# A change to a kernel

A Trainium2 kernel in raw Bass. Each change is traced through the code before it is run; then its result is given, and at the end why.

## The inputs

From the reference program:

~~~python
kernel_name = 'mk_adaln_d2_jaxref_r8_8c1278'
~~~

The reference program's inputs, by name, type and shape:

~~~text
L0_attn_x: float32 [8, 256, 128]
L0_attn_W_dkv: float32 [128, 32]
L0_attn_W_uk: float32 [32, 512]
L0_attn_W_uv: float32 [32, 512]
L0_attn_W_dq: float32 [128, 64]
L0_attn_W_uq: float32 [64, 512]
L0_attn_W_qr: float32 [64, 256]
L0_attn_W_kr: float32 [128, 32]
L0_attn_W_out: float32 [512, 128]
L0_attn_idx_wq: float32 [128, 256]
L0_attn_idx_wk: float32 [128, 64]
L0_attn_idx_w: float32 [4]
L0_attn_raw_delta: float32 [16]
L0_ffn_wqkv: float32 [2, 128, 1536]
L0_ffn_q_scale: float32 [2, 64]
L0_ffn_k_scale: float32 [2, 64]
L0_ffn_wo: float32 [2, 512, 128]
L0_ffn_ln_g: float32 [2, 128]
L0_ffn_ln_b: float32 [2, 128]
L0_ffn_w1: float32 [2, 128, 682]
L0_ffn_b1: float32 [2, 682]
L0_ffn_w2: float32 [2, 341, 128]
L0_ffn_b2: float32 [2, 128]
L0_c: float32 [8, 128]
L0_wmod: float32 [128, 768]
L1_attn_W_qkv: float32 [384, 128]
L1_attn_b_qkv: float32 [384]
L1_attn_W_out: float32 [128, 128]
L1_attn_b_out: float32 [128]
L1_ffn_gate_w: float32 [16, 128]
L1_ffn_expert_bias: float32 [16]
L1_ffn_w_gate: float32 [16, 128, 128]
L1_ffn_w_up: float32 [16, 128, 128]
L1_ffn_w_down: float32 [16, 128, 128]
L1_ffn_shared_gate_w: float32 [128, 128]
L1_ffn_shared_up_w: float32 [128, 128]
L1_ffn_shared_down_w: float32 [128, 128]
L1_c: float32 [8, 128]
L1_wmod: float32 [128, 768]
~~~

## The kernel

This version passes the check below. Parts that the changes do not touch are left out, as marked.

~~~python
import collections
import math
from contextlib import ExitStack
import numpy as np
import concourse.bass as bass
from concourse import mybir
F32 = mybir.dt.float32
BF16 = mybir.dt.bfloat16
U32 = mybir.dt.uint32
ALU = mybir.AluOpType
ACT = mybir.ActivationFunctionType
AX = mybir.AxisListType
P = 128
B, L, D = 8, 256, 128
NS = 2
ROUNDS = B // NS
NT = L // P
H, DH, DR, DC, DQ = 8, 64, 32, 32, 64
IH = 4
LW, RANKS = 64, 32
GT = L - LW
GP = 4
NG = GT // GP
GF = DC + 2 * DR
WIN = 64
HID = 341
HC = [128, 128, 85]
E1, TOPK = 16, 8
H1, D1, HR = 16, 8, 16
WMAX = 192
# ... lines 31 to 42 left out
def shape_constants():
# ... lines 44 to 54 left out
    one = np.ones((DC, RANKS))
# ... lines 56 to 75 left out
    c["mask_w"] = np.where(np.concatenate([ok0, ok1], 1), 0, MASKED).astype(f)
    s0, s1 = np.arange(LW + RANKS)[None, :], np.arange(WMAX)[None, :]
    m0 = np.where(s0 < LW, np.where(s0 <= i - LW, 0, EXCLUDED), np.where(s0 > i, FORWARD, EXCLUDED))
    m0[:LW] = 0
    m1 = np.where(s1 <= i + P - LW, 0, EXCLUDED)
    c["mask_i"] = np.concatenate([m0, m1], 1).astype(f)
# ... lines 82 to 88 stand in the diff
SLOTS = ([("F0", 1.2), ("N0a", 1.2), ("N0b", 2.0), ("F1", 3.5), ("F2", 2.2), ("F3", 2.5), ("F4", 2.8), ("F5", 2.8),
          ("F6", 2.8), ("F7", 2.8), ("F8", 4.0), ("F9", 5.0), ("F10", 4.0),
          ("G0", 2.5), ("G1", 2.6), ("G2", 2.6), ("G3", 3.0), ("G4", 2.6), ("G5", 3.5), ("G6", 3.5), ("G7", 3.0),
          ("A0", 3.0), ("A1", 4.0), ("A2", 4.0), ("A3", 4.0), ("A4", 4.0), ("A5", 2.5), ("A6", 4.0), ("A7", 2.5), ("A8", 2.5),
# ... lines 93 to 151 left out
    "expert_act": ["route_exp", "x_res", "e_silu", "e_silu", "e_silu"] + ["e_tmp", "e_silu", "e_silu"] * 3 + ["e_tmp"],
    "expert_dve": ["comb_ready", "e_hidden"] + ["e_sum", "e_hidden", "e_hidden"] * 4 + ["e_sum"],
# ... lines 154 to 160 stand in the diff
    def __init__(self, sig, s):
        self.sig, self.s, self.r, self.sent = sig, s, 0, collections.Counter()
    def at(self, name, n, r=None):
        r = self.r if r is None else r
        if name in ALONE:
            return self.sig(f"{name}{self.s}"), ALONE[name] * r + n
        group = IN_ORDER[GROUP[name]]
        if n == 0:
            r, n = r - 1, group.count(name)
        places = [i + 1 for i, other in enumerate(group) if other == name]
        return self.sig(f"{GROUP[name]}{self.s}"), len(group) * r + places[n - 1]
    def one(self, name):
        if name in ALONE:
            return self.sig(f"{name}{self.s}"), 1
        group = IN_ORDER[GROUP[name]]
        assert group[self.sent[GROUP[name]] % len(group)] == name, name
        self.sent[GROUP[name]] += 1
        return self.sig(f"{GROUP[name]}{self.s}"), 1
class Steps:
    def __init__(self, eng, sem):
        self.eng, self.sem, self.n = eng, sem, 0
    def mark(self, ins):
        ins.then_inc(self.sem, 1)
        self.n += 1
        return self.n
    def wait(self, n=None):
        self.eng.wait_ge(self.sem, self.n if n is None else n)
    def link(self, ins):
        self.mark(ins)
        self.wait()
ARENA = 12320
class Views:
    def __init__(self, base):
        def part(first, n, rows=P):
            return base[0:rows, first:first + n]
        def three(first, a, n, rows=P):
            return part(first, a * n, rows).rearrange("p (a n) -> p a n", a=a)
        def four(first, a, c, n, rows=P):
# ... lines 199 to 207 stand in the diff
        self.kv_rem = [three(2720 + 192 * i, NT, GF) for i in range(2)]
        self.irel = part(3104, 1024)
        self.q_tmp = [part(3104 + 256 * i, 256) for i in range(4)]
        self.qi = part(4128, 768)
        self.qb = three(4128, H, GF)
        self.cqT = part(4896, L, DQ)
        self.iscore = [part(5152, LW + RANKS), part(5152 + LW + RANKS, WMAX)]
        self.top8 = three(5440, NT, RANKS)
        self.topi = part(5504, NT * RANKS).bitcast(U32).rearrange("p (k n) -> p k n", k=NT)
        self.topb = part(5568, NT * RANKS // 2).bitcast(BF16).rearrange("p (k n) -> p k n", k=NT)
        self.qa = three(5600, H, DC + DR)
        self.gathT = three(3104, NG, DC)
        self.gsc = three(4640, 3, 512)
        self.pdiag = four(4640, NG, GP, H)
# ... lines 222 to 228 stand in the diff
        self.PTa = [part(2176, 768), part(7712, 768)]
        self.kT, self.qT = three(1536, 4, L), three(2560, 4, L)
        self.v = three(3584, 2, 512)
        self.v_mid = three(4608, 4, DH, LW)
        self.own = [part(5120 + 1024 * k, 1024) for k in range(2)]
# ... lines 234 to 254 left out
def program(nc, A, out, idx_scratch, score_scratch):
    ctx = ExitStack()
    with ctx:
# ... lines 258 to 260 left out
        def sig(name):
            if name not in sems:
                sems[name] = ctx.enter_context(nc.semaphore(name))
            return sems[name]
# ... lines 265 to 280 left out
        ident = packed("ident")
        mask_i = packed("mask_i")
        source = packed("source")
        cT = packed("cT")
        w_kv = packed("w_kv")
# ... lines 286 to 292 left out
        ln_gb = packed("ln_gb")
        w1 = weight("w1", [P, 2, 2 * HID], late_loads)
        b1 = packed("b1")
# ... lines 296 to 317 left out
        hot = [hot_ring[:, 0, :], hot_ring[:, 1, :], idxb[:, 0:LW * RANKS], idxb[:, LW * RANKS:2 * LW * RANKS]]
# ... lines 319 to 345 left out
        still = mean_mat[:, :].bitcast(BF16)
# ... lines 347 to 350 left out
        ropeC = sb("ropeC", [P, 6, DR])
        ropeS = sb("ropeS", [P, 6, DR])
# ... lines 353 to 365 left out
        ps = ctx.enter_context(nc.psum_tensor("ps", [P, 8, 512], F32))
        def cols(k):
            return slice(P * k, P * k + P)
        def keys(T):
            return P if T == 0 else WMAX
# ... lines 371 to 382 left out
        def sync_stream(sp, s):
# ... lines 384 to 386 left out
            for r in range(ROUNDS):
                b = NS * r + s
                of.r = r
                for name, _ in SLOTS:
# ... lines 391 to 397 left out
                    if name == "F9":
                        last = before_in_gather(s, r)
                        if last is not None:
                            sp.wait_ge(*Signals(sig, last[0]).at("gather_mm", 12, last[1]))
                        sp.wait_ge(*at("idx_saved", 32))
# ... lines 403 to 406 left out
                    if name in ("G3", "G5", "G7"):
                        n = ("G3", "G5", "G7").index(name)
                        sp.wait_ge(*at("gsc_ready", n + 1))
                        to = score_scratch[s, n, :].rearrange("(m q c) -> q m c", q=4, c=512)
                        for q in range(4):
                            sp.dma_start(to[q], m.gsc[32 * q:32 * q + 32, n, :]).then_inc(sig(f"gsc_saved{s}"), 16)
                    if name in ("G4", "G6", "A0"):
                        n = ("G4", "G6", "A0").index(name)
                        T, p0 = (0, LW) if n == 0 else (1, LW * (n - 1))
                        sp.wait_ge(*at("gsc_saved", 64 * (n + 1)))
                        if n == 0 and r > 0:
                            sp.wait_ge(*at("y_stored", 0))
# ... lines 419 to 432 stand in the diff
                        sp.dma_start(m.x_tok, src).then_inc(sig(f"x_loaded{s}"), 16)
                    if name == "E6":
                        sp.wait_ge(*at("y_ready", 1))
                        sp.dma_start(out[b, :, :].rearrange("(t p) d -> p t d", p=P), m.y).then_inc(sig(f"y_stored{s}"), 16)
                    yield name
        @block.sync
        def _(sp):
            sp.dma_start(delta_row, A["raw_delta"].to_broadcast([P, DR // 2])).then_inc(sig("delta_loaded"), 16)
            sp.dma_start(delta_col, A["delta_col"]).then_inc(sig("delta_loaded"), 16)
            for dst, src in packed_loads:
                sp.dma_start(dst, src).then_inc(sig("packed_loaded"), 16)
            sp.dma_start(mem[0].x_tok, A["x"][0, :, :].rearrange("(t p) d -> p t d", p=P)).then_inc(sig("x_loaded0"), 16)
            sp.dma_start(wmod, A["wmod"]).then_inc(sig("wmod_loaded"), 16)
            for dst, src in absorb_loads:
                sp.dma_start(dst, src).then_inc(sig("absorb_loaded"), 16)
            sp.dma_start(mem[1].x_tok, A["x"][1, :, :].rearrange("(t p) d -> p t d", p=P)).then_inc(sig("x_loaded1"), 16)
            for dst, src in table_rows:
                n = dst.shape[-1] if len(dst.shape) == 2 else dst.shape[1] * dst.shape[2]
                flat = dst if len(dst.shape) == 2 else dst.rearrange("p a n -> p (a n)")
                sp.dma_start(flat, src.to_broadcast([P, n])).then_inc(sig("table_loaded"), 16)
            for dst, src in table_loads:
                sp.dma_start(dst, src).then_inc(sig("table_loaded"), 16)
            for dst, src in late_loads:
                sp.dma_start(dst, src).then_inc(sig("late_loaded"), 16)
# ... lines 457 to 461 left out
        def tensor_stream(pe, s):
# ... lines 463 to 470 left out
            def ln_center(n, src):
                mm(bank[1][:, 0:L], center_mat[:, :], src, start=True, stop=True).then_inc(*one("ln_center"))
# ... lines 473 to 476 left out
            def gather(p):
                n = p // 2
                if p == 0:
                    pe.wait_ge(*at("kv_split", 5))
# ... lines 481 to 484 left out
                if p == 0:
                    keep_busy(bank[0][:, 0:L])
# ... lines 487 to 498 stand in the diff
                keep_busy(bank[2][:, 0:L])
                pe.wait_ge(*at("gath_evac", 4 * n + 4))
                for blk in range(4):
                    for q in range(4):
                        t = 64 * n + 16 * q + 4 * blk
                        c0 = RANKS * (t - 64 * n)
# ... lines 505 to 513 left out
            def att_scores(u):
# ... lines 515 to 518 left out
                else:
                    pe.wait_ge(*at("u_bias", u))
                for i in range(2):
                    for j in range(2):
                        rows_ = slice(DH * j, DH * j + DH)
# ... lines 524 to 526 left out
            def turn_probs(g, u, probs, tail):
# ... lines 528 to 531 left out
                pe.wait_ge(*at("u_prob", 4 * g + u + 1))
# ... lines 533 to 547 left out
            def att_values(u):
                T, PT = u // 2, m.PTa[u % 2]
                values_wait(0, u)
                for h in range(4):
                    lat = m.kvsrc[:, 0, 0:DC] if T == 0 else m.ckv_b
                    last = mm(bank[3][32 * h:32 * h + 32, 0:P], lat, PT[:, cols(h)], start=True, stop=(T == 0))
                if T == 1:
                    for h in range(4):
                        rows_ = slice(64 * (h % 2), 64 * (h % 2) + 64)
# ... lines 557 to 562 stand in the diff
                if u > 0:
                    pe.wait_ge(*at("u_bias", 4 * l + u + 4))
                for i in range(2):
                    for j in range(2):
                        rows_ = slice(DH * j, DH * j + DH)
                        last = mm(bank[j][:, n * i:n * i + n], m.qT[rows_, 2 * half + i, cols(T)],
                                  m.kT[rows_, 2 * half + i, key_cols(T)], start=True, stop=True)
                last.then_inc(*one("u_mm"))
# ... lines 571 to 573 left out
            def win_values(l, u):
# ... lines 575 to 581 left out
                if T == 1:
                    for i in range(2):
                        for j in range(2):
                            h = 4 * half + 2 * i + j
                            rows_ = slice(DH * j, DH * j + DH)
                            mid = m.v_mid[:, h // 2, :] if j == 0 else m.v[rows_, 0, DH * h:DH * h + DH]
# ... lines 588 to 593 stand in the diff
                        .then_inc(*one("qk_mm"))
            def values(l, c):
                mm(bank[c], m.sh[:, cols(c)], wqkv[:, l, 1024:], start=True, stop=True).then_inc(*one("v_mm"))
            def turn_queries(l, k, to):
                keep_busy(bank[to][:, 0:L])
# ... lines 599 to 627 left out
            def expert_ups(i):
                for j, e in enumerate(experts_of(i)):
                    to = bank[1] if i == 0 else bank[2 + j // 2]
# ... lines 631 to 646 left out
            for r in range(ROUNDS):
# ... lines 648 to 666 left out
                keep_busy(bank[0][:, 0:L])
                pe.wait_ge(*at("ln_out", 1))
# ... lines 669 to 678 stand in the diff
                mm(bank[3][:, 0:L], w_qi[:, P:], m.hT, start=True, stop=True)
                mm(bank[3][0:DQ, L:], w_dq[:, :], m.hT, start=True, stop=True).then_inc(*one("a_proj"))
# ... lines 681 to 683 left out
                for T in range(2):
                    n, c0 = (LW, 0) if T == 0 else (WMAX, P)
                    for i in range(2):
                        for j in range(2):
                            rows_ = slice(DH * j, DH * j + DH)
# ... lines 689 to 695 left out
                mm(bank[3], m.cqT[:, cols(0)], w_q2[:, :], start=True, stop=True).then_inc(*one("q2_mm"))
# ... lines 697 to 705 left out
                mm(bank[3], m.cqT[:, cols(1)], w_q2[:, :], start=True, stop=True).then_inc(*one("q2_mm"))
# ... lines 707 to 723 left out
                for i in range(6):
                    if i < 4:
                        if i == 0:
# ... lines 727 to 732 stand in the diff
                        u = i - 1
                        turn_probs(0, u, m.probs_a[u // 2][:, 4 * (u % 2):4 * (u % 2) + 4, 0:P], m.tail_a[u % 2])
                    yield f"A{i}"
# ... lines 736 to 745 stand in the diff
                last.then_inc(*one("a_out"))
                yield "A6"
                keep_busy(bank[3][:, 0:L])
                pe.wait_ge(*at("pdiag_ready", 1))
                for j in range(NG):
# ... lines 751 to 758 left out
                for h in range(H):
                    for q in range(4):
                        rows_ = slice(32 * q, 32 * q + 32)
# ... lines 762 to 769 left out
                for l in range(2):
                    if r == 0 and l == 0:
                        pe.wait_ge(sig("late_loaded"), 16 * len(late_loads))
# ... lines 773 to 779 stand in the diff
                    pe.wait_ge(*at("qk_squared", 4 * l + 2))
                    values(l, 0)
# ... lines 782 to 825 left out
                    for c in range(3):
                        n, c0 = HC[c], P * c
                        to = bank[0][:, L * c:L * c + L] if c < 2 else bank[1][0:n, 0:L]
# ... lines 829 to 831 left out
                    for c in range(3):
                        n, c0 = HC[c], P * c
                        to = bank[3][:, L * c:L * c + L] if c < 2 else bank[2][0:n, 0:L]
# ... lines 835 to 861 left out
                for v in range(4):
                    G, T = v // 2, v % 2
# ... lines 864 to 870 left out
                    for j in range(2):
                        for q in range(4):
                            rows_ = slice(32 * q, 32 * q + 32)
# ... lines 874 to 892 left out
                for v in range(4):
# ... lines 894 to 903 left out
                    for j in range(2):
                        for q in range(4):
                            rows_ = slice(32 * q, 32 * q + 32)
# ... lines 907 to 986 left out
        def scalar_stream(act, st, s):
# ... lines 988 to 990 left out
            def copy(dst, src):
                return act.activation(dst, src, ACT.Copy)
# ... lines 993 to 995 left out
            def ln_rstd(n):
# ... lines 997 to 1000 left out
            def split_copy(i, src, n):
                if n > 0:
                    act.wait_ge(*at("kv_split", n))
                copy(m.kv_part[i], src).then_inc(*one("kv_split"))
# ... lines 1005 to 1021 left out
            def queries_out(k):
                act.wait_ge(*at("q_turned", k + 1))
                copy(m.qaT[:, :, cols(k)], bank[0].rearrange("p (i n) -> p i n", i=4)).then_inc(*one("qa_copied"))
                t0, t1, p0 = (0, LW, LW) if k == 0 else (LW, GT, 0)
                for i in range(2):
                    src = bank[1 + i][0:GF, :].rearrange("p (h t) -> p t h", h=4)[:, p0:P, :]
# ... lines 1028 to 1045 left out
            def values_out(l, c):
                act.wait_ge(*at("v_mm", 2 * l + c + 1))
                copy(m.v[:, c, :], bank[c]).then_inc(*one("v_copied"))
            def middle_values_out():
                even = bank[0][LW:P, :].rearrange("p (i j n) -> p i j n", j=2, n=DH)[:, :, 0, :]
                copy(m.v_mid, even).then_inc(*one("v_copied"))
            def rescale(l, k):
# ... lines 1053 to 1055 left out
                act.activation(rs[s][:, k, :], rs[s][:, k, :], ACT.Exp, scale=-0.5, bias=shift_col[:, :]).then_inc(*one("rs_ready"))
            def queries_turned(l, k, at_):
                act.wait_ge(*at("q_turn", 2 * l + k + 1))
                copy(m.qT[:, :, cols(k)], bank[at_].rearrange("p (i n) -> p i n", i=4)).then_inc(*one("q_copied"))
            def keys_turned(l, k, at_):
                act.wait_ge(*at("k_turn", 2 * l + k + 1))
                copy(m.kT[:, :, cols(k)], bank[at_].rearrange("p (i n) -> p i n", i=4)).then_inc(*one("k_copied"))
            for r in range(ROUNDS):
# ... lines 1064 to 1066 left out
                copy(m.xT, bank[0][:, 0:L]).then_inc(*one("xT_copied"))
# ... lines 1068 to 1070 left out
                ln_rstd(0)
                yield "N0b"
# ... lines 1073 to 1079 stand in the diff
                copy(m.qi[:, 512:768], bank[3][:, 0:L]).then_inc(*one("a_copied"))
                act.wait_ge(*at("kr_abs", 1))
                st.link(act.activation(m.kr_abs, m.kr_abs, ACT.Exp, scale=-1.0))
                act.activation(m.kr_abs, m.kr_abs, ACT.Ln, bias=one_col[:, :]).then_inc(*one("kr_log"))
                copy(m.cqT, bank[3][0:DQ, L:]).then_inc(*one("a_copied"))
                yield "F1"
                act.wait_ge(*at("iscore_mm", 1))
                for j in range(2):
# ... lines 1088 to 1094 stand in the diff
                query_parts(0)
                yield "F4"
                split_copy(1, m.kv_rem[0], 2)
# ... lines 1098 to 1110 left out
                        gathered_out(p // 2 - 1)
                    yield f"G{p + 1}"
# ... lines 1113 to 1118 stand in the diff
                        copy(m.oTa[:, u % 2, cols(u // 2)], bank[3][:, 0:P]).then_inc(*one("u_out"))
                    if i < 4:
                        T, half = i // 2, i % 2
                        table(act, LN_AND_EXP)
                        act.wait_ge(*at("u_bias", i + 1))
                        for h in range(4):
                            probs = m.probs_a[T][:, 4 * half + h, :]
                            ins = act.activation(probs, probs, ACT.Exp, bias=nb[s][:, i, h:h + 1], scale=SCALE_A,
                                                 accum_out=ls[s][:, i, h:h + 1])
                        ins.then_inc(*one("u_exp"))
# ... lines 1129 to 1140 stand in the diff
                yield "A7"
                yield "A8"
                ln_square(1)
                yield "N1a"
                ln_rstd(1)
                yield "N1b"
                for l in range(2):
# ... lines 1148 to 1163 left out
                    for i in range(6):
# ... lines 1165 to 1173 left out
                        if i < 4:
# ... lines 1175 to 1177 left out
                            act.wait_ge(*at("u_bias", 4 * l + i + 5))
# ... lines 1179 to 1183 left out
                            ins.then_inc(*one("u_exp"))
# ... lines 1185 to 1187 left out
                    yield f"M0.{l}"
                    ln_square(2 + l)
# ... lines 1190 to 1195 stand in the diff
                        if c != 1:
                            act.wait_ge(*at("f_g", 2 * l + 1 + c // 2))
                        src = bank[0][:, L * c:L * c + L] if c < 2 else bank[1][0:n, 0:L]
                        ins = act.activation(m.gelu[0:n, c, :], src, ACT.Gelu, bias=b1[0:n, l, 1, c:c + 1])
# ... lines 1200 to 1213 left out
                src = bank[3][:, 0:L].rearrange("p (c e j d) -> p c e j d", c=NT, e=8, j=2)
# ... lines 1215 to 1301 left out
        def vector_stream(dve, st, s):
# ... lines 1303 to 1305 left out
            def ln_scaled(n, dst, scale, bias):
                dve.wait_ge(*at("ln_rstd", n + 1))
                st.link(dve.tensor_tensor(dst, bank[1][:, 0:L], m.rstd, ALU.mult))
                dve.tensor_scalar(dst, dst, scale, bias, ALU.mult, ALU.add).then_inc(*one("ln_out"))
# ... lines 1310 to 1314 left out
            def normed(g, u, probs, tail):
# ... lines 1316 to 1319 left out
                ins = dve.tensor_tensor(part, part, bc(rl[s][:, u, :], 2, P), ALU.mult)
                if u >= 2:
                    rest = probs[:, :, P:WMAX] if g == 0 else probs[:, :, 0:first]
                    ins = dve.tensor_tensor(tail.rearrange("p (h n) -> p h n", h=4), rest,
                                            bc(rl[s][:, u, :], 2, WMAX - P), ALU.mult)
                if g == 0:
                    part = probs[:, :, keys(u // 2):]
                    ins = dve.tensor_tensor(part, part, bc(rl[s][:, u, :], 2, RANKS), ALU.mult)
# ... lines 1328 to 1355 left out
            def expert_sum(g):
                if g == 0:
                    dve.wait_ge(*at("e_down", 1))
                    dve.tensor_copy(m.y, bank[2][:, 0:L].rearrange("p (k n) -> p k n", k=NT)).then_inc(*one("e_sum"))
# ... lines 1360 to 1363 left out
                for j in range(2):
                    if j == 1:
                        st.wait()
                    for k in range(NT):
                        e = 4 * g - 4 + j
                        ins = dve.scalar_tensor_tensor(m.y[:, k, :], bank[2][:, 256 * j + P * k:256 * j + P * k + P],
# ... lines 1370 to 1373 left out
            for r in range(ROUNDS):
                of.r = r
                b = NS * r + s
                yield "F0"
                yield "N0a"
# ... lines 1379 to 1400 stand in the diff
                done = [None, None]
                st.mark(dve.tensor_copy(m.iscore[0][:, LW:], mask_i[:, LW:LW + RANKS]))
                for h in range(IH):
                    for T in range(2):
                        n = LW if T == 0 else WMAX
                        first = 512 * (h % 2) + (LW * (h // 2) if T == 0 else P + WMAX * (h // 2))
                        iv = m.iscore[T][:, 0:n]
                        add = mask_i[:, (LW + RANKS) * T:(LW + RANKS) * T + n] if h == 0 else iv
                        if h > 0:
                            st.wait(done[T])
                        ins = dve.scalar_tensor_tensor(iv, m.irel[:, first:first + n], idx_w[:, h:h + 1], add, ALU.mult, ALU.add)
# ... lines 1412 to 1440 left out
                for p in range(6):
                    if p == 0:
# ... lines 1443 to 1445 left out
                        dve.tensor_scalar(hot[3], idxb[:, 2 * piece:], source[:, 1:2], None, ALU.is_equal)\
# ... lines 1447 to 1449 left out
                            dve.wait_ge(*Signals(sig, last[0]).at("gathT_mm", 3, last[1]))
                    if p == 4:
# ... lines 1452 to 1458 stand in the diff
                    yield f"G{p + 1}"
                yield "G7"
                for i in range(6):
                    if 0 < i < 5:
                        T, half = (i - 1) // 2, (i - 1) % 2
                        normed(0, i - 1, m.probs_a[T][:, 4 * half:4 * half + 4, :], m.tail_a[half])
                    if i < 4:
# ... lines 1466 to 1472 left out
                        dve.wait_ge(*at("u_mm", i + 1))
                        maxima(i, n, probs, mask_a_bf[:, P * T:P * T + n], lambda h: mx_gathered[s][:, i, h:h + 1])
                        dve.tensor_scalar(nb[s][:, i, :], mx[s][:, i, :], -SCALE_A, None, ALU.mult).then_inc(*one("u_bias"))
# ... lines 1476 to 1486 left out
                for q in range(4):
                    ins = dve.scalar_tensor_tensor(xl[:, q], bank[q][:, 0:48].rearrange("p (j t) -> p j t", t=GP),
                                                   modT[:, 2, b:b + 1], xl[:, q], ALU.mult, ALU.add)
                ins.then_inc(*one("x_updated"))
                yield "A8"
                yield "N1a"
                modulated(1, m.fT, 4)
# ... lines 1494 to 1499 stand in the diff
                    square_sums(l, 0)
                    rotated(l, 1)
# ... lines 1502 to 1506 left out
                    for i in range(6):
# ... lines 1508 to 1511 left out
                        if i < 4:
                            dve.wait_ge(*at("u_mm", 4 * l + i + 5))
# ... lines 1514 to 1517 left out
                            dve.scalar_tensor_tensor(nb[s][:, i, :], mx[s][:, i, :], -1.0, cqs[s][:, i // 2, 4 * (i % 2):4 * (i % 2) + 4],
                                                     ALU.mult, ALU.mult).then_inc(*one("u_bias"))
# ... lines 1520 to 1522 left out
                    dve.wait_ge(*at("f_o", l + 1))
                    st.link(dve.tensor_tensor(m.fT, bank[0][:, 0:L], m.fT, ALU.add))
# ... lines 1525 to 1532 stand in the diff
                            dve.wait_ge(*at("f_a", 2 * l + 1 + c // 2))
                            dve.wait_ge(*at("f_gelu", 2 * l + 1 + c // 2))
                        src = bank[3][:, L * c:L * c + L] if c < 2 else bank[2][0:n, 0:L]
                        ins = dve.scalar_tensor_tensor(m.hh[0:n, c, :], src, b1[0:n, l, 0, c:c + 1], m.gelu[0:n, c, :],
                                                       ALU.add, ALU.mult)
# ... lines 1538 to 1557 left out
                for v in range(4):
                    G, T = v // 2, v % 2
# ... lines 1560 to 1562 left out
                    for half in range(2):
                        src = ps[:, 4 * s + 2 * half:4 * s + 2 * half + 2, :].rearrange("p q (j n) -> p q j n", j=2)
                        to = mx1[s][:, T, 8 * G + 4 * half:8 * G + 4 * half + 4].rearrange("p (q j) -> p q j", j=2)
                        st.mark(dve.tensor_reduce(to, src, AX.X, ALU.max))
                    st.wait()
                    to = m.mneg[:, T, G, :].rearrange("p (h n) -> p h n", n=HR)[:, :, D1]
# ... lines 1569 to 1571 left out
                for G in range(2):
                    for j in range(2):
                        to = m.q_own[:, G, j, :]
                        ins = dve.scalar_tensor_tensor(to, bank[0][:, L * G:L * G + L], own_head[:, j:j + 1], to, ALU.mult, ALU.add)
# ... lines 1576 to 1622 left out
        def _(dve):
# ... lines 1624 to 1679 left out
            def other_tables():
# ... lines 1681 to 1685 left out
                for l in range(2):
                    for T in range(2):
                        ins = dve.tensor_tensor(xtab[:, l, T, :], xpos[:, T, :], qk_scale[:, l, :], ALU.mult)
# ... lines 1689 to 1701 left out
        def pool_stream(pool, st, s):
# ... lines 1703 to 1705 left out
            def rope(k):
# ... lines 1707 to 1712 left out
                for i, dsts in ((0, (m.qa[:, :, DC:],)), (1, (m.qb[:, :, DC:2 * DC], m.qb[:, :, 2 * DC:]))):
# ... lines 1714 to 1717 left out
                    for dst in dsts:
                        ins = pool.tensor_tensor(dst, v8(q_c), v8(q_s), ALU.add)
# ... lines 1720 to 1722 left out
            def added(l, k):
                for j in range(2):
                    own, turned = m.own[k][:, 512 * j:512 * j + 512], m.turned[k][:, 512 * j:512 * j + 512]
                    pool.wait_ge(*at("qk_parts", 4 * l + 2 * k + j + 1))
                    ins = pool.tensor_tensor(own, own, turned, ALU.add)
# ... lines 1728 to 1731 left out
            def refined(l, k):
# ... lines 1733 to 1738 left out
                pool.tensor_scalar(cqs[s][:, k, :], g[:, 0:H], 8.0, None, ALU.mult).then_inc(*one("rs_final"))
            def normed_keys(l, k):
                own = m.own[k][:, 512:].rearrange("p (h n) -> p h n", h=H)
                pool.tensor_tensor(own, own, bc(rs[s][:, k, H:], 2, DH), ALU.mult).then_inc(*one("k_ready"))
            for r in range(ROUNDS):
                of.r = r
# ... lines 1745 to 1751 stand in the diff
                pool.tensor_tensor(m.kv_rem[1], m.kv_rem[0], m.kv_part[1], ALU.subtract).then_inc(*one("kv_split"))
                yield "F5"
                yield "F6"
                yield "F7"
                rope(1)
# ... lines 1757 to 1763 left out
                pool.memset(m.probs_a[0][0:LW, :, P:], MASKED).then_inc(*one("late_masked"))
                for i in range(8):
                    yield f"G{i}"
                for i in range(6):
                    if i == 5:
                        pool.wait_ge(*at("gsc_saved", 192))
                        pool.memset(m.pdiag, 0.0).then_inc(*one("pdiag_zero"))
# ... lines 1771 to 1833 left out
def lay_out(a):
# ... lines 1835 to 1852 left out
    qs, ks = n["L0_ffn_q_scale"], n["L0_ffn_k_scale"]
# ... lines 1854 to 1867 left out
    bias = n["L1_attn_b_qkv"].reshape(H1, 3, D1)
# ... lines 1869 to 1903 left out
~~~

## The check

Each version is built for the chip and then run in the instruction-level simulator with its race detector on. The run must end, and the outputs must be finite and agree with the reference within bounds. A version can fail by a data race, a semaphore race, a deadlock, NaN or inf, wrong values, a read of memory that it has not written, or a refusal by the build. The simulator fills memory that was never written with NaN and refuses most reads of bytes that still belong to an earlier tile.

## Change 1, to the kernel above

~~~diff
--- before.py
+++ after.py
@@ -82,7 +82,7 @@
     c["own_head"] = (np.arange(P)[:, None] // HR % 2 == np.arange(2)[None, :]).astype(f)
     row = np.arange(P)
     c["sum_rows"] = ((row[:, None] % HR == D1) & (row[:, None] // HR == row[None, :] // HR)).astype(f)
-    c["source"] = (np.arange(P)[:, None] + np.array([[0, P]])).astype(f)
+    c["source"] = np.stack([np.arange(P), P + np.arange(P) % LW], 1).astype(f)
     return c
 LAYER = [("Q0", 3.5), ("Q1", 4.0), ("Q2", 3.5), ("Q3", 4.0), ("Q4", 2.5),
          ("W0", 2.5), ("W1", 3.3), ("W2", 3.3), ("W3", 3.5), ("W4", 3.0), ("W5", 2.0), ("M0", 2.2)]
@@ -154,7 +154,7 @@
 }
 GROUP = {name: group for group, names in IN_ORDER.items() for name in names}
 ALONE = {"x_loaded": 16, "kv_split": 5, "q_ready": 2, "idx_saved": 32, "idx_part0": 16, "idx_part1": 16, "idx_part2": 16, "gsc_saved": 192, "gsc_back0": 64,
-         "gsc_back1": 128, "xg_loaded": 192, "ln_out": 6, "u_mm": 12, "u_bias": 12, "u_exp": 12, "u_prob": 12,
+         "gsc_back1": 128, "ln_out": 6, "u_mm": 12, "u_bias": 12, "u_exp": 12, "u_prob": 12,
          "u_turned": 18, "u_pt_act": 12, "u_pt_dve": 6, "u_pv": 12, "u_out": 12, "x_own": 2, "e_pool": 4, "y_ready": 1,
          "y_stored": 16}
 class Signals:
@@ -199,9 +199,9 @@
             return part(first, a * c * n, rows).rearrange("p (a c n) -> p a c n", a=a, c=c)
         self.xT, self.fT, self.sh = (part(L * i, L) for i in range(3))
         self.sq, self.rstd, self.hT = (part(L * i, L) for i in range(3, 6))
-        self.kvsrc = three(1536, NT, GF)
-        self.ckv_b, self.ckv_c = part(1728, DC), part(1760, DC)
-        self.kr_abs, self.kr_raw = three(1792, NT, DR), three(1856, NT, DR)
+        self.kvsrc = three(1536, NT + 1, GF)
+        self.ckv_b, self.ckv_c = part(1824, DC), part(1856, DC)
+        self.kr_abs, self.kr_raw = three(11552, NT + 1, DR), three(11648, NT + 1, DR)
         self.kaT = part(1920, L)
         self.ka = four(2176, NT, 2, DC + DR)
         self.kv_part = [part(2432 + 96 * i, 96).bitcast(BF16).rearrange("p (k n) -> p k n", k=NT) for i in range(3)]
@@ -222,7 +222,6 @@
         self.qaT = three(6176, 4, L)
         self.qbT = three(7200, GT, H, GF)
         self.oTa = three(7200, 2, L)
-        self.xg = three(768, 3, P)
         self.og = four(1152, 12, GP, H)
         self.probs_a = [three(8736, H, P + RANKS), three(10016, H, WMAX + RANKS)]
         self.tail_a = [part(1152, 256), part(8480, 256)]
@@ -419,14 +418,6 @@
                         for t in range(GP):
                             own = score_scratch[s, n, :].rearrange("(t h g u r) -> t u g h r", t=GP, h=H, g=16, u=GP)
                             sp.dma_start(m.probs_a[T][p0 + t:p0 + LW:GP, :, keys(T):], own[t, t]).then_inc(sig(f"gsc_back{T}{s}"), 16)
-                    if name in ("A2", "A4"):
-                        T = (0, 1)[name == "A4"]
-                        sp.wait_ge(*at("u_prob", 2 * T + 2))
-                        for n in ([0] if T == 0 else [1, 2]):
-                            p0 = LW if n == 0 else LW * (n - 1)
-                            for t in range(GP):
-                                src = m.probs_a[T][p0 + t:p0 + LW:GP, :, keys(T):]
-                                sp.dma_start(m.xg[:, n, RANKS * t:RANKS * t + RANKS], src).then_inc(sig(f"xg_loaded{s}"), 16)
                     if name == "E0" and r + 1 < ROUNDS:
                         sp.wait_ge(*at("x_pv", 2))
                         src = A["x"][b + NS, :, :].rearrange("(t p) d -> p t d", p=P)
@@ -487,12 +478,18 @@
                 pe.wait_ge(*at("hot_ready", n + 1))
                 for g in (2 * p, 2 * p + 1):
                     part = slice(512 * (g % 4), 512 * (g % 4) + 512)
-                    terms = [(m.kv_part[i][:, 0, :], hot[n][:, part]) for i in range(3)]
-                    if n == 2:
-                        terms += [(m.kv_part[i][:, 1, :], hot[3][:, part]) for i in range(3)]
-                    for i, (l_, r_) in enumerate(terms):
-                        last = mm(bank[g % 2][0:GF, :], l_, r_, start=(i == 0), stop=(i == len(terms) - 1))
-                    last.then_inc(*one("gather_mm"))
+                    for i in range(3):
+                        last = mm(bank[g % 2][0:GF, :], m.kv_part[i][:, 0, :], hot[n][:, part], start=(i == 0), stop=(n < 2 and i == 2))
+                    if n < 2:
+                        last.then_inc(*one("gather_mm"))
+                if n == 2:
+                    for i in range(3):
+                        for g in (2 * p, 2 * p + 1):
+                            part = slice(512 * (g % 4), 512 * (g % 4) + 512)
+                            rows_ = slice(64 * (g % 2), 64 * (g % 2) + 64)
+                            last = mm(bank[g % 2][0:GF, :], m.kv_part[i][rows_, 1, :], hot[3][rows_, part], start=False, stop=(i == 2))
+                            if i == 2:
+                                last.then_inc(*one("gather_mm"))
             def gathered_scores(n):
                 if n > 0:
                     pe.wait_ge(*at("gsc_ready", n))
@@ -557,6 +554,15 @@
                         last = mm(bank[3][32 * h:32 * h + 32, 0:P], m.ckv_c[rows_, :], PT[rows_, 512 + P * (h // 2):640 + P * (h // 2)],
                                   start=False, stop=True)
                 last.then_inc(*one("u_pv"))
+            def turn_gathered():
+                pe.wait_ge(*at("u_prob", 4))
+                for h in range(H):
+                    for T in range(2):
+                        rows_, to, n = (slice(LW, P), 0, 16) if T == 0 else (slice(0, P), 16, 32)
+                        for t in range(GP):
+                            last = mm(bank[1][RANKS * t:RANKS * t + RANKS, NG * h + to:NG * h + to + n],
+                                      m.probs_a[T][rows_, h, keys(T):], ident[rows_, rows_.start + t::GP], start=True, stop=True)
+                last.then_inc(*one("xg_turned"))
             def win_scores(l, u):
                 T, half = u // 2, u % 2
                 n = keys(T)
@@ -588,6 +594,13 @@
                             last = mm(bank[3][rows_, cols(i)], mid, PT[rows_, 512 + P * i:640 + P * i],
                                       start=False, stop=(i == 1))
                 last.then_inc(*one("u_pv"))
+            def layer_biases():
+                for l in range(2):
+                    for i in range(2):
+                        for c in range(3):
+                            n, c0, to = HC[c], HID * i + P * c, 6 * l + 3 * i + c
+                            last = mm(bank[3][0:n, to:to + 1], w1[:, l, c0:c0 + n], ln_gb[:, l, 1:2], start=True, stop=True)
+                last.then_inc(sig("b1_mm"), 1)
             def queries_keys(l, k):
                 for j in range(2):
                     mm(bank[2 * k + j], m.sh[:, cols(k)], wqkv[:, l, 512 * j:512 * j + 512], start=True, stop=True)\
@@ -669,10 +682,12 @@
                 mm(bank[0][:, 0:L], w_ki[:, :], m.hT, start=True, stop=True)
                 mm(bank[0][:, L:], w_qi[:, 0:P], m.hT, start=True, stop=True).then_inc(*one("a_proj"))
                 for k in range(NT):
-                    mm(bank[2][:, 64 * k:64 * k + 64], m.hT[:, cols(k)], w_kv[:, :], start=True, stop=True)
-                mm(bank[2][:, 128:160], m.hT[:, LW:LW + P], w_kv[:, 0:DC], start=True, stop=True)
+                    mm(bank[2][:, 128 * k:128 * k + 64], m.hT[:, cols(k)], w_kv[:, :], start=True, stop=True)
+                mm(bank[2][:, 192:224], m.hT[:, LW:LW + P], w_kv[:, 0:DC], start=True, stop=True)
                 for j in range(2):
-                    last = mm(bank[2][LW * j:LW * j + LW, 160:192], m.hT[:, L - LW:], w_kv[:, 0:DC], start=True, stop=True)
+                    rows_ = slice(LW * j, LW * j + LW)
+                    mm(bank[2][rows_, 64:128], m.hT[:, P:P + LW], w_kv[:, :], start=True, stop=True)
+                    last = mm(bank[2][rows_, 224:256], m.hT[:, L - LW:], w_kv[:, 0:DC], start=True, stop=True)
                 last.then_inc(*one("kv_proj"))
                 if r > 0:
                     pe.wait_ge(*at("e_tmp", 0))
@@ -727,6 +742,8 @@
                             pe.wait_ge(*at("gathT_ready", 3))
                             pe.wait_ge(*at("gsc_ready", 3))
                         att_scores(i)
+                    if i == 5:
+                        turn_gathered()
                     if i >= 2:
                         att_values(i - 2)
                     if 0 < i < 5:
@@ -736,10 +753,6 @@
                 if r == 0:
                     pe.wait_ge(sig("w_vo4_set"), 1)
                 keep_busy(bank[2][:, 0:L])
-                pe.wait_ge(*at("xg_loaded", 192))
-                for n in range(3):
-                    last = pe.transpose(bank[2][:, cols(n)], m.xg[:, n, :], ident[:, :])
-                last.then_inc(*one("xg_turned"))
                 pe.wait_ge(*at("u_out", 4))
                 for i in range(2):
                     last = mm(bank[0][:, L:], w_vo4[:, i, :], m.oTa[:, i, :], start=(i == 0), stop=(i == 1))
@@ -773,7 +786,11 @@
                     if l == 0:
                         keep_busy(bank[0][:, 0:L])
                     pe.wait_ge(*at("shifted", 4 * l + 2))
+                    if (r, s, l) == (0, 0, 0):
+                        layer_biases()
                     queries_keys(l, 0)
+                    if (r, s, l) == (0, 0, 0):
+                        pe.wait_ge(sig("b1_set"), 2)
                     queries_keys(l, 1)
                     yield f"Q0.{l}"
                     pe.wait_ge(*at("qk_parts", 4 * l + 1))
@@ -1073,7 +1090,7 @@
                 act.wait_ge(*at("a_proj", 1))
                 copy(m.qi[:, 0:512], bank[0]).then_inc(*one("a_copied"))
                 act.wait_ge(*at("kv_proj", 1))
-                rope = bank[2][:, 0:P].rearrange("p (k n) -> p k n", k=NT)[:, :, DC:]
+                rope = bank[2][:, 0:192].rearrange("p (k n) -> p k n", k=NT + 1)[:, :, DC:]
                 act.activation(m.kr_abs, rope, ACT.Abs).then_inc(*one("kr_abs"))
                 table(act, LN_AND_EXP)
                 act.wait_ge(*at("a_proj", 2))
@@ -1088,7 +1105,7 @@
                     act.activation(m.irel[:, 512 * j:512 * j + 512], bank[j], ACT.Relu).then_inc(*one("irel"))
                 yield "F2"
                 act.wait_ge(*at("kvsrc_ready", 1))
-                split_copy(0, m.kvsrc, 0)
+                split_copy(0, m.kvsrc[:, 0:2, :], 0)
                 yield "F3"
                 act.wait_ge(*at("ka_turned", 1))
                 copy(m.kaT, bank[2][:, 0:L]).then_inc(*one("ka_copied"))
@@ -1113,6 +1130,13 @@
                 gathered_out(2)
                 yield "G7"
                 for i in range(6):
+                    if i == 5:
+                        act.wait_ge(*at("xg_turned", 1))
+                        act.wait_ge(*at("pdiag_zero", 1))
+                        for t in range(GP):
+                            part = slice(RANKS * t, RANKS * t + RANKS)
+                            ins = copy(m.pdiag[part, :, t, :], bank[1][part, 0:H * NG].rearrange("p (h j) -> p j h", j=NG))
+                        ins.then_inc(*one("pdiag_ready"))
                     if i >= 2:
                         u = i - 2
                         act.wait_ge(*at("u_pv", u + 1))
@@ -1129,12 +1153,6 @@
                     if 0 < i < 5:
                         turned_out(0, i - 1, m.PTa[(i - 1) % 2])
                     yield f"A{i}"
-                act.wait_ge(*at("xg_turned", 1))
-                act.wait_ge(*at("pdiag_zero", 1))
-                for t in range(GP):
-                    part = slice(RANKS * t, RANKS * t + RANKS)
-                    ins = copy(m.pdiag[part, :, t, :], bank[2][part, 0:3 * P].rearrange("p (j h) -> p j h", h=H))
-                ins.then_inc(*one("pdiag_ready"))
                 yield "A6"
                 act.wait_ge(*at("og_mm", 1))
                 copy(m.og, bank[3][:, 0:3 * P].rearrange("p (j t h) -> p j t h", t=GP, h=H)).then_inc(*one("og_ready"))
@@ -1190,6 +1208,8 @@
                     yield f"N{2 + l}a"
                     ln_rstd(2 + l)
                     yield f"N{2 + l}b"
+                    if r == 0 and l == 0:
+                        act.wait_ge(sig("b1_set"), 2)
                     table(act, ACT.Gelu)
                     for c in range(3):
                         n = HC[c]
@@ -1379,22 +1399,23 @@
                 modulated(0, m.hT, 1)
                 yield "N0b"
                 dve.wait_ge(*at("kr_abs", 1))
-                kv = bank[2][:, 0:P].rearrange("p (k n) -> p k n", k=NT)
+                kv = bank[2][:, 0:192].rearrange("p (k n) -> p k n", k=NT + 1)
                 dve.tensor_copy(m.kr_raw, kv[:, :, DC:])
                 dve.tensor_copy(m.kvsrc[:, :, 0:DC], kv[:, :, 0:DC])
-                dve.tensor_copy(m.ckv_b, bank[2][:, 128:160])
-                st.link(dve.tensor_copy(m.ckv_c, bank[2][:, 160:192]))
+                dve.tensor_copy(m.ckv_b, bank[2][:, 192:224])
+                st.link(dve.tensor_copy(m.ckv_c, bank[2][:, 224:256]))
                 yield "F1"
                 dve.wait_ge(*at("kr_log", 1))
                 st.link(dve.scalar_tensor_tensor(m.kvsrc[:, :, DC:2 * DC], m.kr_raw, 0.0, m.kr_abs, ALU.max, ALU.add))
                 dve.tensor_scalar(m.kvsrc[:, :, 64:80], m.kvsrc[:, :, 48:64], -1.0, None, ALU.mult)
                 dve.tensor_copy(m.kvsrc[:, :, 80:96], m.kvsrc[:, :, 32:48]).then_inc(*one("kvsrc_ready"))
                 dve.wait_ge(*at("kvsrc_ready", 1))
-                st.mark(dve.tensor_tensor(m.kr_raw, m.kvsrc[:, :, 32:64], ropeC[:, 4:6, :], ALU.mult))
-                st.link(dve.tensor_tensor(m.kr_abs, m.kvsrc[:, :, 64:96], ropeS[:, 4:6, :], ALU.mult))
+                own, kc, ks = m.kvsrc[:, 0::2, :], m.kr_raw[:, 0:NT, :], m.kr_abs[:, 0:NT, :]
+                st.mark(dve.tensor_tensor(kc, own[:, :, 32:64], ropeC[:, 4:6, :], ALU.mult))
+                st.link(dve.tensor_tensor(ks, own[:, :, 64:96], ropeS[:, 4:6, :], ALU.mult))
                 for j in range(2):
-                    dve.tensor_copy(m.ka[:, :, j, 0:DC], m.kvsrc[:, :, 0:DC])
-                    ins = dve.tensor_tensor(m.ka[:, :, j, DC:], m.kr_raw, m.kr_abs, ALU.add)
+                    dve.tensor_copy(m.ka[:, :, j, 0:DC], own[:, :, 0:DC])
+                    ins = dve.tensor_tensor(m.ka[:, :, j, DC:], kc, ks, ALU.add)
                 ins.then_inc(*one("ka_ready"))
                 yield "F2"
                 dve.wait_ge(*at("irel", 2))
@@ -1452,7 +1473,7 @@
                         dve.wait_ge(*at("gathT_mm", 1))
                     for g in (2 * p, 2 * p + 1):
                         c0 = 512 * (g % 4)
-                        dve.wait_ge(*at("gather_mm", g + 1))
+                        dve.wait_ge(*at("gather_mm", g + 1 if p < 4 else 2 * p + 2))
                         dve.tensor_tensor(gath[:, g // 4 % 2, c0:c0 + 512].rearrange("p (t r) -> p t r", r=RANKS),
                                           bank[g % 2][0:GF, :].rearrange("p (t r) -> p t r", r=RANKS),
                                           bc(rank_tab[:, :], 1, 16), ALU.mult).then_inc(*one("gath_evac"))
@@ -1494,6 +1515,12 @@
                 dve.wait_ge(*at("ln_out", 2))
                 shift()
                 yield "N1b"
+                if (r, s) == (0, 0):
+                    dve.wait_ge(sig("b1_mm"), 1)
+                    bias = bank[3][:, 0:12].rearrange("p (l i c) -> p l i c", l=2, i=2)
+                    dve.tensor_tensor(b1[:, :, :, 0:2], b1[:, :, :, 0:2], bias[:, :, :, 0:2], ALU.add).then_inc(sig("b1_set"), 1)
+                    dve.tensor_tensor(b1[0:HC[2], :, :, 2:3], b1[0:HC[2], :, :, 2:3], bias[0:HC[2], :, :, 2:3], ALU.add)\
+                       .then_inc(sig("b1_set"), 1)
                 for l in range(2):
                     rotated(l, 0)
                     yield f"Q0.{l}"
@@ -1525,8 +1552,12 @@
                     shift()
                     yield f"M0.{l}"
                     yield f"N{2 + l}a"
-                    ln_scaled(2 + l, m.hT, ln_gb[:, l, 0:1], ln_gb[:, l, 1:2])
+                    dve.wait_ge(*at("ln_rstd", 3 + l))
+                    dve.scalar_tensor_tensor(m.hT, bank[1][:, 0:L], ln_gb[:, l, 0:1], m.rstd, ALU.mult, ALU.mult)\
+                       .then_inc(*one("ln_out"))
                     yield f"N{2 + l}b"
+                    if r == 0 and l == 0:
+                        dve.wait_ge(sig("b1_set"), 2)
                     for c in range(3):
                         n = HC[c]
                         if c != 1:
@@ -1745,7 +1776,7 @@
                 for name in ("F0", "N0a", "N0b", "F1", "F2", "F3"):
                     yield name
                 pool.wait_ge(*at("kv_split", 1))
-                pool.tensor_tensor(m.kv_rem[0], m.kvsrc, m.kv_part[0], ALU.subtract).then_inc(*one("kv_split"))
+                pool.tensor_tensor(m.kv_rem[0], m.kvsrc[:, 0:2, :], m.kv_part[0], ALU.subtract).then_inc(*one("kv_split"))
                 rope(0)
                 yield "F4"
                 pool.wait_ge(*at("kv_split", 3))
~~~

### Trace

1. The diff in order, without judgement.
- `c["source"]`: column 1 becomes `P + p % 64`.
- `ALONE`: `xg_loaded` goes.
- `Views`: `kvsrc` becomes three slots of 96; `ckv_b`, `ckv_c`, `kr_abs`, `kr_raw` move; `xg` goes.
- Sync: the A2/A4 DMAs into `xg` go.
- Tensor `gather`: for n = 2 the chunk-1 terms run on 64 rows, banks 0 and 1 in turn.
- Tensor `turn_gathered`: new, bank 1, `xg_turned`; the A6 transposes go.
- Tensor `layer_biases`: new, bank 3 columns 0:12, `b1_mm`, with a wait on `b1_set`.
- Tensor `kv_proj`: new columns in bank 2.
- Scalar: three-slot rope, `split_copy` slice, pdiag copy moved into A5, `b1_set` wait.
- Vector: three-slot copies, `own` slices, `gather_mm` wait, b1 addition, layer norm without its shift.
- Pool: `kv_rem[0]` slice.

2. Arena addresses. `kvsrc` is 1536 + 288 = 1824; `ckv_b` runs 1824–1856, `ckv_c` 1856–1888, and `kaT` starts at 1920. These fit the old span 1536–1920. `kr_abs` is 11552–11648 and `kr_raw` 11648–11744. `probs_a[1]` is 10016 + 8·224 = 11808, so both lie in its tail. Does anything write that tail while kr is live? Kr is used through the vector engine's F2 slot. `probs_a[1]` is written by the G6/A0 DMAs and by A-stage work, long after. The printed pool memset is of `probs_a[0]`, ending at 10016.

3. Can something of the previous round still live at 11552–11744? `y` and `x_tok` are in left-out view lines. The wait `at("y_stored", 0)` before the first `probs_a` DMA hints that `y` might share this region; 11808–12320 is also exactly 512 words, room for two 256-word tiles. The deciding lines are left out. This stays an open risk, not a finding.

4. Projection. Bank 2 columns: k = 0 at 0:64, k = 1 at 128:192, `ckv_b` 192:224, `ckv_c` 224:256. The j loop writes 64:128 on rows 0:64 and 64:128 from tokens 128..191. All of 0:256 is written on all 128 partitions. Scalar and vector view 0:192 as three slots of 64: slot 0 tokens 0–127, slot 1 the doubled 128–191, slot 2 tokens 128–255. `own = m.kvsrc[:, 0::2, :]` takes slots 0 and 2, which the key path needs. Vector still waits on `kr_abs` after scalar, so the two do not read bank 2 together. `kc` and `ks` have shape [128, 2, 32] like `ropeC[:, 4:6, :]`. `kc` overwrites `kr_raw` only after `kvsrc_ready`, which follows its last read. This part closes.

5. Gather data. `kv_part` keeps two slots, taken from `kvsrc[:, 0:2, :]`; slot 1 holds tokens 128–191 twice. Is token 192 or above ever wanted? The score row has `WMAX` = 192 columns, so indices end at 191. `hot[3]` compares with 128 + p % 64, so rows 0–63 and rows 64–127 each hold a full one-hot. Even g uses rows 0:64 into bank 0, odd g rows 64:128 into bank 1; each sums the token once. No doubling.

6. Gather accumulation and counts. For p = 4, g = 8 and 9: three matmuls each, the first with `start=True` and none stopped, then six with `start=False`. Each bank has one open group, so the PSUM page of the Trainium skill, where a start clears bits across a bank and its quadrants, raises nothing. Row tiles 0 and 64 may overlap in time; does that collide? They target different banks. The full-row matmuls before share rows with both. `gather_mm` rises 8 times for p = 0..3, then twice each for p = 4 and 5, giving 12. Vector waits for 10 at p = 4 and 12 at p = 5. No printed wait sits between the two g, so no cycle arises.

7. `turn_gathered`. For T = 0: lhsT is 64 rows by 32 ranks, rhs `ident[64:128, 64+t::4]` with 16 columns. For T = 1: 128 rows and 32 columns. Output is partitions 32t..32t+31, columns 48h + 0:16 and 48h + 16:48; the last column is 48·7 + 47 = 383 < 512. Token 64 + 4j + t lands at j, and the scalar copy reads `"p (h j) -> p j h"` into [32, 48, 8]. The layout agrees with `pdiag[part, :, t, :]`. Every region is one start-and-stop matmul, so shared zero regions do no harm. T = 0 and T = 1 use overlapping array rows, and neighbours go to different quadrants.

8. Is bank 1 free at A5? `att_scores` uses it last at i = 3; `u_prob` 4 follows `u_bias` 4 and the exponentials, so its score readers are finished. `turn_probs`' banks are left out; it runs while banks 0 and 1 hold the next unit's scores, which speaks for bank 2 or 3. The values go to bank 3. The next printed bank 1 use follows the `pdiag_ready` wait in A6.

9. A5 order. Scalar waits for `xg_turned`, then `pdiag_zero`, copies, then waits for `u_pv` 4. Tensor issues `turn_gathered` before `att_values(3)`; that one needs `turned_out(0, 3)`, issued by scalar in A4. `pdiag_zero` comes from pool on `gsc_saved` 192, independent of scalar's A5. No cycle. The names between the old and new places, `u_pv` and `u_out`, are in `ALONE`, so the in-order asserts in `one` still see `xg_turned` before `a_out` and `pdiag_ready` before `og_ready`.

10. Removed DMA. Its waits on `xg_loaded` and the A6 transposes go with it. Its reads of `probs_a` are now tensor reads ordered by `xg_turned`. The printed lines leave no reader of `xg` behind.

11. Biases. `to = 6l + 3i + c` covers 0..11. W1 columns are 341i + 128c, the last 341 + 256 + 85 = 682 = 2·HID. Vector reads columns c < 2 on 128 rows and c = 2 on 85 rows, all written. `late_loaded` is awaited just before; `w1` already pairs with the fp32 `hT`, and `ln_gb` is packed early. Bank 3 was last read by vector's A7 update, before `shifted`. `queries_keys(0, 0)` writes banks 0 and 1; the next writes 2 and 3 after `b1_set` reaches 2.

12. Deadlock over `b1_mm`? On vector the wait sits after `yield "N1b"`, so it belongs to slot Q0.0, as `layer_biases` does. Tensor needs `shifted`, sent earlier by vector. Vector sends `b1_set` before `rotated(0, 0)`. Both consumers wait for 2 before use, in both streams at r = 0. The norm now gives g·center·rstd and the shift reaches the sum through `w1`: algebraically equal. `ln_out` still rises once per layer.

13. Forecast. Every printed path closes. The riskiest new access is scalar's write of `kr_abs` at 11552 in a later round, against the store of `y`; the same-round overlap with `probs_a[1]` closes by the G6 and A0 slots, but the location of `y` is left out. Second is bank 1 in `turn_gathered`, which the `u_prob` 4 wait closes for the scores. A pass is forecast, with a data race as the alternative.

Verdict before the run: it passes the check (chance of passing: 73 in 100).

### Result

The version passed the check.

## Why change 1 passed

A near version deadlocked:

~~~text
DeadlockException: Deadlock detected!
simulate(): machine quiescent with 24 timeline(s) still parked — deadlock:
  core 0 I-1155: parked on SemWait { wait: SyncWait { sync_type: semaphore, id: 168, ant_name: Some("qkv_dve0"), wait_mode: sem_ge_imm, wait_value: Some(1), wait_reg: None }, receive_overhead_ns: 12 }
  core 0 I-12460: parked on SemWait { wait: SyncWait { sync_type: semaphore, id: 213, ant_name: Some("b1_mm"), wait_mode: sem_ge_imm, wait_value: Some(1), wait_reg: None }, receive_overhead_ns: 7 }
[cut]
~~~

From that version to this one:

~~~diff
--- before.py
+++ after.py
@@ -595,4 +595,11 @@
                                       start=False, stop=(i == 1))
                 last.then_inc(*one("u_pv"))
+            def layer_biases():
+                for l in range(2):
+                    for i in range(2):
+                        for c in range(3):
+                            n, c0, to = HC[c], HID * i + P * c, 6 * l + 3 * i + c
+                            last = mm(bank[3][0:n, to:to + 1], w1[:, l, c0:c0 + n], ln_gb[:, l, 1:2], start=True, stop=True)
+                last.then_inc(sig("b1_mm"), 1)
             def queries_keys(l, k):
                 for j in range(2):
@@ -780,5 +787,9 @@
                         keep_busy(bank[0][:, 0:L])
                     pe.wait_ge(*at("shifted", 4 * l + 2))
+                    if (r, s, l) == (0, 0, 0):
+                        layer_biases()
                     queries_keys(l, 0)
+                    if (r, s, l) == (0, 0, 0):
+                        pe.wait_ge(sig("b1_set"), 2)
                     queries_keys(l, 1)
                     yield f"Q0.{l}"
~~~

The place most easily broken is the new handshake over the layer biases. Vector, in the first round of stream 0, stops at `dve.wait_ge(sig("b1_mm"), 1)` before `rotated(0, 0)`; only `last.then_inc(sig("b1_mm"), 1)` in `layer_biases` raises that semaphore. Tensor issues it after `pe.wait_ge(*at("shifted", 4 * l + 2))`. Vector calls `shift()` before `yield "N1b"` and waits after it, so the wait on `shifted` does not need the biases, and no cycle forms.

The near version lacks both `layer_biases` and its call. Its message shows `b1_mm` parked at `wait_value: Some(1)`: no instruction raises it. The other shown wait, `qkv_dve0` at 1, is likely downstream, since vector never gets to its later work; the message does not name the engine.

The rule comes from the code and the message: a wait needs an increment that can be reached without it. On the return side, `b1_set` is raised twice by vector, and tensor waits for 2 before `queries_keys(l, 1)`, whose `bank[2 * k + j]` reaches bank 3, where the sums lie. That hunk also restores this guard; no run of a version with the sums but without the guard is shown.

The trace in hindsight. Steps 11 and 12 decided it: `b1_mm` has its increment, `shifted` precedes the wait, and `b1_set` reaches 2.

One reason in step 8 goes beyond the printed lines: "the next printed bank 1 use follows the `pdiag_ready` wait in A6". Vector's printed update before `yield "A8"` reads `bank[q][:, 0:48]`, but the lines that refill bank 1 are left out, so no printed line shows that order. Two slot names are false: tensor's `pdiag_ready` wait stands after `yield "A6"`, so it belongs to A7 and not A6 as step 8 says, and the update that step 11 calls A7 ends in `yield "A8"`, so it belongs to A8; neither changes the order argued.

Steps 2, 3, 8 and 10 rested on left-out lines: the place of `y`, the banks of `turn_probs`, other users of `xg`. The pass settles the doubts on `kr_abs` and bank 1 for this check in the simulator, not for the chip. Recounted and right: 12 `gather_mm`, last column 383, W1 width 682, `probs_a[1]` end 11808.

To carry over. When a change adds a two-way semaphore handshake between engines, find the increment for each new wait and check that the producer reaches it without needing anything the waiting engine does afterwards.
